# A change to a kernel

A Trainium2 kernel in raw Bass. Each change is traced through the code before it is run; then its result is given, and at the end why.

## The inputs

The reference program's inputs, by name, type and shape:

~~~text
x: float32 [2, 2048, 512]
condB_tauraws: float32 [2]
cond_256: float32 [2, 128]
condB_bn2: float32 [2]
cond_1024: float32 [2, 512]
itok_B_0_30: int32 [2]
itok_B_0_8: int32 [2]
itok_B_0_7: int32 [2]
L0_cond_tau_ctx: float32 []
L0_cond_Wg: float32 [512, 1024]
L0_cond_bg: float32 [512]
L0_cond_Wn1: float32 [128, 512]
L0_cond_bn1: float32 [128]
L0_cond_Wsoma: float32 [512, 512]
L0_cond_bsoma: float32 [512]
L0_cond_Wtemp: float32 [512, 512]
L0_cond_btemp: float32 [512]
L0_cond_Wout: float32 [512, 512]
L0_cond_gamma: float32 [512]
L0_cond_beta: float32 [512]
L1_cond_W: float32 [32, 512, 512]
L1_cond_b: float32 [32, 512]
L2_cond_W1: float32 [10, 512, 128]
L2_cond_b1: float32 [10, 128]
L2_cond_W2: float32 [10, 128, 512]
L2_cond_b2: float32 [10, 512]
L2_cond_gamma: float32 [10, 512]
L2_cond_beta: float32 [10, 512]
L3_cond_weight: float32 [8, 512, 512]
L3_cond_bias: float32 [8, 512]
~~~

## The kernel

This version passes the check below. Parts that the changes do not touch are left out, as marked.

~~~python
from contextlib import ExitStack
import concourse.bass as bass
from concourse import mybir
P = 128
BLK = 512
ALU = mybir.AluOpType
ACT = mybir.ActivationFunctionType
F32 = mybir.dt.float32
F32R = mybir.dt.float32r
I32 = mybir.dt.int32
U16 = mybir.dt.uint16
EPS = 1e-5
def after(engine, semaphore, count):
    if not isinstance(count, int) or count > 0:
        engine.wait_ge(semaphore, count)
def residual_chain_kernel(nc: bass.Bass, t: dict, out: bass.AP):
    B, SEQ, E = t["x"].shape
    NC = E // P
    NBLK = B * SEQ // BLK
    PER_SEQ = SEQ // BLK
    TILES = BLK // P
# ... lines 22 to 24 left out
    LAST = NBLK - 1
    BY_TOKEN = NBLK - 2
    assert NC == 4 and TILES == 4 and D == 2 and B == 2 and H == P and A == P and NBLK == 8
# ... lines 28 to 30 left out
    n_scratch = nc.dram_tensor("n_scratch", (NBLK, P, TILES, E), F32, kind="Internal").ap()
    xt_scratch = nc.dram_tensor("xt_scratch", (NBLK, P, NC, BLK), F32, kind="Internal").ap()
    mod_rows = nc.dram_tensor("mod_scratch", (D, BLK), F32, kind="Internal").ap()
    with ExitStack() as ctx:
# ... lines 35 to 48 left out
        x_pairs, x_planes = sb("x_pairs", [P, NC, BLK]), sb("x_planes", [P, NC, BLK])
# ... lines 50 to 66 left out
        cols = {n: col_all[:, a:a + s] for (n, _), a, s in zip(vectors, firsts, sizes)}
# ... lines 68 to 86 left out
        pt = [ctx.enter_context(nc.psum_tensor(f"pt{i}", [P, 512], F32)) for i in range(2)]
        pc = [ctx.enter_context(nc.psum_tensor(f"pc{i}", [P, 512], F32)) for i in range(2)]
        pm = [ctx.enter_context(nc.psum_tensor(f"pm{i}", [P, 512], F32)) for i in range(4)]
# ... lines 90 to 101 left out
        l1_in = [[sem(f"l1_in{b}{half}") for half in range(2)] for b in range(B)]
        l2_in, l3_in = ([sem(f"{n}{b}") for b in range(B)] for n in ("l2_in", "l3_in"))
        lw_in, b3_in = sem("lw_in"), sem("b3_in")
        yn_in, yx_in = sem("yn_in"), sem("yx_in")
# ... lines 106 to 125 left out
        (y_sum, y_lo, x2_lo, hid_lo, ln2_stats, ln2_mv, x3_sum, x3_lo, out_ready) = (
            sem(n) for n in ("y_sum", "y_lo", "x2_lo", "hid_lo", "ln2_stats", "ln2_mv", "x3_sum", "x3_lo",
                             "out_ready"))
        ln2_rstd, stats_seen = sem("ln2_rstd"), sem("stats_seen")
        l1_hi, l1_lo, l2_hi, l2_lo, l3_hi, l3_lo = (
            sem(n) for n in ("l1_hi", "l1_lo", "l2_hi", "l2_lo", "l3_hi", "l3_lo"))
        l1_eye, l3_eye, l3_turned, bias_done = (sem(n) for n in ("l1_eye", "l3_eye", "l3_turned", "bias_done"))
        def l1_w(b):
            return (wg_h[:, NC:2 * NC, :], wg_l[:, NC:2 * NC, :]) if b == 0 else (wo_h[:, :, :], wo_l[:, :, :])
# ... lines 135 to 142 left out
        l1_raw = [x_planes, stage_b]
        l2_raw = [mod[:, :, :], gate[:, :, :]]
        l3_raw = stage_b[:, :, :]
        def adapter_parts(b):
            return [(l2_raw[b][:, 0, :].rearrange("p (k a) -> p k a", k=NC),) + w1_w(b),
                    (l2_raw[b][:, 1, :],) + w2_w(b)]
        def n_tile(i, k):
            return (x_planes if isinstance(i, int) and i == 1 else x_pairs)[:, k, :]
# ... lines 151 to 162 left out
        def x3_of(j):
            return x_planes if turned_by_pe(j) else stage_b
        pairs16 = x_pairs[:, :, :].rearrange("p k q -> p (k q)").bitcast(U16).rearrange("p (g q) -> p g q", q=BLK)
        planes16 = x_planes[:, :, :].rearrange("p k q -> p (k q)").bitcast(U16).rearrange(
# ... lines 167 to 202 left out
        def turns_y(i):
            return BY_TOKEN <= i + 1 < NBLK
        def l3_bank(j, k):
            if turns_y(j + 2):
# ... lines 207 to 211 left out
        def _(sp):
            def load_weight(n):
                _, src, raw = L0W[n]
# ... lines 215 to 218 left out
                sp.dma_start(raw[:, :, :], src).then_inc(weight_in[n], 16)
# ... lines 220 to 222 left out
            def turn_x(i, ready, count):
                after(sp, ready, count)
                sp.dma_start(pairs16, x_halves[bass.ds(i * BLK, BLK), :], transpose=True).then_inc(x_turned, 16)
            def spread(done):
                for half in range(2):
                    for s in range(2):
                        sp.dma_start(planes16[64 * s:64 * s + 64, :, half, :],
                                     pairs16[half::2, s::2, :]).then_inc(done, 16)
            def spread_x(i, ready, count):
                sp.wait_ge(x_turned, i * 16)
                after(sp, ready, count)
# ... lines 234 to 260 left out
            for (_, src), a, s in zip(vectors, firsts, sizes):
# ... lines 262 to 283 left out
            which = [sp.value_load(idx[0:1, n:n + 1], min_val=0, max_val=m)
                     for n, m in enumerate([31, 31, 9, 9, 7, 7])]
# ... lines 286 to 293 left out
            def load_l1_half(b, half):
                src = t["L1_cond_W"][bass.ds(cat(b), 1)].rearrange("a (k p) o -> p (a k) o", p=P)
                part = slice(2 * half, 2 * half + 2)
                sp.dma_start(l1_raw[b][:, part, :], src[:, part, :]).then_inc(l1_in[b][half], 16)
            def load_l2(b):
                sp.dma_start(l2_raw[b][:, 0, :].rearrange("p (k a) -> p k a", k=NC),
                             t["L2_cond_W1"][bass.ds(lang(b), 1)].rearrange(
                                 "a (k p) h -> p (a k) h", p=P)).then_inc(l2_in[b], 16)
                sp.dma_start(l2_raw[b][:, 1, :], t["L2_cond_W2"][bass.ds(lang(b), 1)].rearrange(
                    "a p o -> (a p) o")).then_inc(l2_in[b], 16)
            def load_l3(b):
                sp.dma_start(l3_raw, t["L3_cond_weight"][bass.ds(subj(b), 1)].rearrange(
                    "a (k p) c -> p (a k) c", p=P)).then_inc(l3_in[b], 16)
            def load_b3(b):
                sp.dma_start(mod[:, b, :], t["L3_cond_bias"][bass.ds(subj(b), 1), :].rearrange(
                    "a c -> (a c)").partition_broadcast(P)).then_inc(b3_in, 16)
            def load_n_half(i, dest, half):
                part = slice(2 * half, 2 * half + 2)
                sp.dma_start(dest, block_of(n_scratch, i)[:, part, :]).then_inc(yn_in, 16)
            def load_xt_half(i, half):
# ... lines 314 to 320 stand in the diff
                sp.wait_ge(y_lo, i * NC)
                for half in range(2):
                    load_xt_half(i, half)
            def store_out(j, k):
                sp.wait_ge(out_ready, j * TILES + k + 1)
                sp.dma_start(tile_of(out_tiles, j, k), out_tile(j, k)).then_inc(out_done[k % 2], 16)
            def move_n2(j):
                sp.wait_ge(n2_squares, j * TILES)
                if j == 1:
                    sp.wait_ge(x3_lo, NC)
                else:
                    sp.wait_ge(n2_scaled, (j - 1) * NC)
                for q in range(4):
                    for a in range(4):
                        part, tok = slice(32 * a, 32 * a + 32), slice(P * a, P * a + P)
                        sp.dma_start(x_planes[32 * q:32 * q + 32, :, tok],
                                     squares_q[part, :, q, :]).then_inc(n2_in, 16)
            turn_n(LAST - 2)
            spread_n(LAST - 2)
            store_xt(LAST)
            with nc.allow_non_contiguous_dma(reason="bias columns, a few hundred words"):
                for b in range(B):
                    sp.dma_start(seq["b1"][:, b, :], cols_of(t["L1_cond_b"], cat(b))).then_inc(lw_in, 16)
                    sp.dma_start(seq["lb1"][:, b, 0:1], cols_of(t["L2_cond_b1"], lang(b))).then_inc(lw_in, 16)
                    for n, src in (("b2", "L2_cond_b2"), ("gamma2", "L2_cond_gamma"), ("beta2", "L2_cond_beta")):
                        sp.dma_start(seq[n][:, b, :], cols_of(t[src], lang(b))).then_inc(lw_in, 16)
            sp.wait_ge(n_spread, (LAST - 1) * 64)
            for half in range(2):
                load_n_half(0, x_pairs[:, 2 * half:2 * half + 2, :], half)
            store_n(LAST - 2)
            load_l1_half(0, 0)
            load_l1_half(0, 1)
# ... lines 353 to 362 stand in the diff
            store_n(LAST - 1)
            sp.wait_ge(temp_hi, NBLK * NC)
            sp.wait_ge(temp_lo, NBLK * NC)
            load_l3(0)
# ... lines 367 to 372 stand in the diff
            load_b3(1)
# ... lines 374 to 385 stand in the diff
            store_out(0, 0)
            load_y(3)
            store_out(0, 1)
            for i in range(2, NBLK):
                move_n2(i - 1)
                if i == 2:
                    load_y(4)
                    store_out(0, 2)
                    store_out(0, 3)
                    continue
                store_out(i - 2, 0)
                store_out(i - 2, 1)
                if i + 2 < NBLK:
                    load_y(i + 2)
                store_out(i - 2, 2)
# ... lines 401 to 404 left out
            for s in range(2):
                sp.wait_ge(out_done[s], 16 * 2 * NBLK)
        @block.gpsimd
        def _(pool):
# ... lines 409 to 417 left out
            for n, src in enumerate(("itok_B_0_30", "itok_B_0_8", "itok_B_0_7")):
                pool.dma_start(idx[0:1, 2 * n:2 * n + 2], t[src].rearrange("(a k) -> a k", a=1)).then_inc(idx_in, 16)
            eps, minus_half, minus_three, half = (const[:, q, :] for q in range(4))
            for c, value in ((eps, EPS), (minus_half, -0.5), (minus_three, -3.0), (half, 0.5)):
                nc.gpsimd.memset(c, value).then_inc(pool_step, 1)
            pool.wait_ge(pool_step, 5)
            def norm_scale(at, j, have_mv, done, between=None):
# ... lines 425 to 427 left out
                nc.gpsimd.tensor_tensor(nbias[:, :], mv[:, :, 0], half, ALU.mult).then_inc(pool_step, 1)
# ... lines 429 to 447 left out
            def norm2_scale(j):
                norm_scale(j * 8 + (5 + NBLK * 8), j, ln2_mv, ln2_rstd)
            def carry_context(i, k):
                pool.wait_ge(ctx_scan, i * NC + NC)
                nc.gpsimd.tensor_tensor(carry[:, 0, :], ctx_t[:, :, BLK - 1],
                                        keep[:, k:k + 1].to_broadcast([P, NC]),
                                        ALU.mult).then_inc(ctx_carry, 1)
            def carry_traces(i, m, k):
                pool.wait_ge(traces, i * (D * NC) + (m + 1) * D)
                nc.gpsimd.tensor_tensor(carry[:, 1:1 + D, m], stage_b[:, m % 2::2, BLK - 1],
                                        keep[:, k:k + 1].to_broadcast([P, D]),
                                        ALU.mult).then_inc(tr_carry, 1)
            def add_eye(chunks, first, eye):
                for q, chunk in enumerate(chunks):
                    o = slice((first + q) * P, (first + q + 1) * P)
                    nc.gpsimd.tensor_tensor(chunk[:, o], chunk[:, o], ident[:, :], ALU.add).then_inc(eye, 1)
            def l1_residual(b):
# ... lines 465 to 473 stand in the diff
            def step(i, first=False, ends=False, last=False):
                k = 0 if ends else 1
                carry_context(i, k)
# ... lines 477 to 486 stand in the diff
                    norm1_scale(i - 1, lambda: carry_traces(i, 2, k))
                carry_traces(i, 3, k)
            pool.wait_ge(setup_v, 4)
            step(0, first=True)
            with pool.Fori(1, PER_SEQ - 1) as i:
                step(i)
            step(PER_SEQ - 1, ends=True)
            with pool.Fori(PER_SEQ, LAST) as i:
                step(i)
            step(LAST, last=True)
# ... lines 497 to 516 stand in the diff
            def product(acc, pairs, start=True, stop=True):
                n = len(pairs)
                for q, (ah, al, bh, bl) in enumerate(pairs):
                    nc.tensor.matmul(acc, ah, bh, start=start and q == 0, stop=False)
                    nc.tensor.matmul(acc, ah, bl, start=False, stop=False)
                    last = nc.tensor.matmul(acc, al, bh, start=False, stop=stop and q == n - 1)
                return last
            def turn(acc, sources, stop=True):
                for q, src in enumerate(sources):
                    last = nc.tensor.matmul(acc[:, q * P:(q + 1) * P], src, ident[:, :], is_transpose=True,
                                            start=(q == 0), stop=stop and (q == 3), skip_group_check=True)
                return last
            def out_cols(m):
                return slice(m * P, (m + 1) * P)
            def prepare(n, chunks):
                pe.wait_ge(weight_in[n], 16)
                raw = L0W[n][2]
                for k in chunks:
# ... lines 535 to 538 left out
                    pieces = ([raw[:, 0, out_cols(q)] for q in range(4)] if n == WN1 else
                              [raw[:, q, out_cols(k)] for q in range(4)])
                    turn(pm[c % 4], pieces).then_inc(w_turned, 1)
            def prepare_behind(lists, m):
                for n, chunks in lists[m]:
                    prepare(n, chunks)
# ... lines 545 to 552 left out
            def of_x(wh, wl, at, o):
                return [(wh[:, at + c, o], wl[:, at + c, o], x_h[:, c, :], x_l[:, c, :]) for c in range(NC)]
            def first_products():
# ... lines 556 to 559 left out
                for q, (ah, al, bh, bl) in enumerate(pairs):
# ... lines 561 to 569 left out
                for q, (ah, al, bh, bl) in enumerate(pairs):
                    last = nc.tensor.matmul(pt[0][:, :], al, bh, start=False, stop=(q == NC - 1))
                last.then_inc(h1_mm, 1)
                pe.wait_ge(xcopy, TILES)
                for q, pair in enumerate(of_x(wg_h, wg_l, NC, out_cols(0))):
                    pe.wait_ge(w_hi, W_BEFORE[WGC] + q + 1)
                    pe.wait_ge(w_lo, W_BEFORE[WGC] + q + 1)
                    last = product(u_bank[0][:, :], [pair], start=(q == 0), stop=(q == NC - 1))
                last.then_inc(u_mm, 1)
# ... lines 579 to 610 left out
            def temp_product(j, chunks):
                for c in chunks:
                    pe.wait_ge(temp_hi, j * NC + (c + 1))
                    pe.wait_ge(temp_lo, j * NC + (c + 1))
                    for m in range(NC):
# ... lines 616 to 620 left out
                        last = nc.tensor.matmul(pm[m][:, :], wt_l[:, c, o], t_h[:, c, :], start=False,
                                                stop=(c == NC - 1))
                        if c == NC - 1:
                            last.then_inc(wt_mm, 1)
            def out_product(j, k):
                tok = out_cols(k)
                for c in range(NC):
# ... lines 628 to 630 left out
                    last = product(pm[k][:, :], [(s_h[:, c, tok], s_l[:, c, tok], wo_h[:, c, :], wo_l[:, c, :])],
                                   start=(c == 0), stop=(c == NC - 1))
                last.then_inc(wo_mm, 1)
# ... lines 634 to 684 left out
            with pe.Fori(2, NBLK) as i:
# ... lines 686 to 692 left out
            def turn_y(i, c):
                if c == 0:
                    pe.wait_ge(yn_in, i * 32 + 32)
                    pe.wait_ge(out_ready, (i - 3) * TILES)
                if c >= 2:
                    pe.wait_ge(y_sum, i * NC + (c - 1))
                turn(pt[c % 2], [n_tile(i, k)[:, out_cols(c)] for k in range(TILES)]).then_inc(ty_done, 1)
            def l1_product(i, b, m):
# ... lines 701 to 709 left out
                wh, wl = l1_w(b)
                product(l1_bank(i, m)[:, :], of_x(wh, wl, 0, out_cols(m))).then_inc(l1_mm, 1)
            def w1_product(i, b):
                pe.wait_ge(l2_hi, b * 2 + 2)
                pe.wait_ge(l2_lo, b * 2 + 2)
                pe.wait_ge(x2_hi, i * NC + NC - 1)
                pe.wait_ge(x2_lo, i * NC + NC - 1)
                wh, wl = w1_w(b)
                c_h, c_l = x2_parts_of(i)
                pairs = [(wh[:, c, :], wl[:, c, :], c_h[:, c, :], c_l[:, c, :]) for c in range(NC)]
# ... lines 720 to 724 left out
            def xx_product(i, b, k):
# ... lines 726 to 730 left out
                if k < 3 and i >= 2 and turns_y(i):
                    pe.wait_ge(out_ready, (i - 2) * TILES + k + 1)
                tok = out_cols(k)
                turn(pm[k], [x2_of(i)[:, c, tok] for c in range(NC)], stop=False)
                wh, wl = w2_w(b)
                hh, hl = h_h[:, tok], h_l[:, tok]
                nc.tensor.matmul(pm[k][:, :], hh, wh, start=False, stop=False, skip_group_check=True)
                nc.tensor.matmul(pm[k][:, :], hl, wh, start=False, stop=False, skip_group_check=True)
                nc.tensor.matmul(pm[k][:, :], hh, wl, start=False, stop=True,
                                 skip_group_check=True).then_inc(xx_mm, 1)
            def turn_n2(j):
                pe.wait_ge(n2_act, n2_acts(j))
                pe.wait_ge(n2_dve, 2 if j == 0 else 4)
                for c in range(NC):
                    turn(n2_bank(j, c), [stage_a[:, k, out_cols(c)] for k in range(TILES)]).then_inc(tn_done, 1)
            def l3_tile(j, k):
                b = j // PER_SEQ
                if turns_y(j + 2) and k < 3:
                    pe.wait_ge(n2_act, n2_acts(j + 1))
                elif turns_y(j + 2):
                    pe.wait_ge(y_sum, (j + 3) * NC + 3)
# ... lines 752 to 757 stand in the diff
                wh, wl = l3_w(b)
                ch, cl = x3_parts_of(j)
                for c in range(NC):
                    if k == 0:
                        pe.wait_ge(x3_hi, j * NC + c + 1)
                        pe.wait_ge(x3_lo, j * NC + c + 1)
                    last = product(l3_bank(j, k)[:, :], [(ch[:, c, tok], cl[:, c, tok], wh[:, c, :], wl[:, c, :])],
                                   start=(c == 0), stop=(c == NC - 1))
                last.then_inc(l3_mm, 1)
            def first_step2():
                for m in range(1, NC):
                    l1_product(1, 0, m)
                turn_n2(0)
                w1_product(1, 0)
                pe.wait_ge(l3_hi, NC)
                pe.wait_ge(l3_lo, NC)
# ... lines 774 to 793 left out
            def step2(i):
                b = i // PER_SEQ
                l1_product(i, b, 0)
                l1_product(i, b, 1)
                if turns_y(i):
# ... lines 799 to 802 left out
                if turns_y(i):
# ... lines 804 to 812 left out
            def last_blocks():
# ... lines 814 to 818 left out
                wh, wl = l3_w(1)
                for c in range(NC):
                    pe.wait_ge(x3_hi, LAST * NC + c + 1)
                    pe.wait_ge(x3_lo, LAST * NC + c + 1)
                    for k in range(TILES):
                        if c == 0:
                            pe.wait_ge(out_ready, (LAST - 1) * TILES + k + 1)
                        tok, bank = out_cols(k), l3_bank(LAST, k)
                        nc.tensor.matmul(bank[:, :], t_h[:, c, tok], wh[:, c, :], start=(c == 0), stop=False)
                        nc.tensor.matmul(bank[:, :], t_h[:, c, tok], wl[:, c, :], start=False, stop=False)
                        last = nc.tensor.matmul(bank[:, :], t_l[:, c, tok], wh[:, c, :], start=False,
                                                stop=(c == NC - 1))
                        if c == NC - 1:
                            last.then_inc(l3_mm, 1)
            temp_product(LAST, range(NC))
            pe.wait_ge(l1_hi, NC)
            pe.wait_ge(l1_lo, NC)
            pe.wait_ge(soma_g, NBLK * NC)
# ... lines 837 to 856 left out
            pe.wait_ge(l1_hi, 2 * NC)
            pe.wait_ge(l1_lo, 2 * NC)
            for i in range(PER_SEQ, NBLK):
# ... lines 860 to 862 left out
        def _(act):
            def prepare(n, chunks):
                for k in chunks:
                    c = W_BEFORE[n] + k
                    hi, _ = w_dest(n, k)
                    act.wait_ge(w_turned, c + 1)
                    nc.scalar.activation(hi, pm[c % 4][:, :], ACT.Identity, scale=W_SCALE[n]).then_inc(w_hi, 1)
            def prepare_behind(lists, m):
                for n, chunks in lists[m]:
                    prepare(n, chunks)
# ... lines 873 to 951 left out
            def linear_hi(b, chunks):
                for k in chunks:
                    act.wait_ge(l1_eye, b * NC + k + 1)
                    nc.scalar.activation(l1_w(b)[0][:, k, :], l1_raw[b][:, k, :], ACT.Identity).then_inc(l1_hi, 1)
            def traces_part(i, last=False):
                z_tanh(i, 0)
                z_tanh(i, 1)
                if last:
                    act.wait_ge(u_mm, NBLK * NC)
# ... lines 961 to 964 left out
                if not last:
# ... lines 966 to 968 left out
                if not last:
                    weave_x(i + 1, 2)
                soma_gelu(i, 0)
                if not last:
# ... lines 973 to 980 left out
                if not last:
                    for c in range(NC):
                        x_hi_part(i + 1, c)
            def step(i, last=False):
# ... lines 985 to 992 left out
                traces_part(i, last)
# ... lines 994 to 1037 left out
            with act.Fori(2, LAST) as i:
                step(i)
            step(LAST, last=True)
            def adapter_hi(b):
                act.wait_ge(l2_in[b], 32)
                for raw, wh, _ in adapter_parts(b):
                    nc.scalar.activation(wh, raw, ACT.Identity).then_inc(l2_hi, 1)
# ... lines 1045 to 1047 left out
            def y_hi_part(i, c):
                act.wait_ge(y_sum, i * NC + (c + 1))
                if c == 0:
                    after(act, l1_mm, i * NC)
                nc.scalar.activation(x_h[:, c, :], ctx_t[:, c, :], ACT.Identity,
                                     bias=cols["beta"][:, c:c + 1]).then_inc(y_hi, 1)
            def x2_parts(i, m):
                b = i // PER_SEQ
                act.wait_ge(l1_mm, i * NC + (m + 1))
                after(act, w1_mm, i)
                nc.scalar.activation(x2_parts_of(i)[0][:, m, :], l1_bank(i, m)[:, :], ACT.Identity,
                                     bias=seq["b1"][:, b, m:m + 1])
                if i >= 2:
                    act.wait_ge(xx_mm, (i - 1) * TILES)
                    act.wait_ge(x3_sum, (i - 1) * NC)
                nc.scalar.activation(x2_of(i)[:, m, :], l1_bank(i, m)[:, :], ACT.Identity,
                                     bias=seq["b1b2"][:, b, m:m + 1]).then_inc(x2_hi, 1)
            def x3_hi_part(j, m):
                if j == LAST - 1:
                    act.wait_ge(w1_mm, NBLK)
# ... lines 1068 to 1070 left out
                bias = {"bias": seq["beta_b2"][:, j // PER_SEQ, m:m + 1]} if turned_by_pe(j) else {}
                nc.scalar.activation(x3_parts_of(j)[0][:, m, :], x3_of(j)[:, m, :], ACT.Identity,
                                     **bias).then_inc(x3_hi, 1)
            def scale_n2(j, m):
                b = j // PER_SEQ
                act.wait_ge(n2_in, j * 256)
                nc.scalar.activation(stage_b[:, m, :].rearrange("p (k a i) -> p k a i", k=TILES, a=4),
                                     x_planes[:, m, :].rearrange("p (a k i) -> p k a i", k=TILES, a=4), ACT.Identity,
                                     bias=seq["beta_b2"][:, b, m:m + 1],
                                     scale=seq["gamma2"][:, b, m:m + 1]).then_inc(n2_scaled, 1)
            def relu_part(i):
                act.wait_ge(w1_mm, i + 1)
                after(act, hid_lo, i)
                nc.scalar.activation(h1[:, :], l1_bank(i, 0)[:, :], ACT.Relu,
                                     bias=seq["lb1"][:, i // PER_SEQ, 0:1]).then_inc(relu_done, 1)
                act.wait_ge(relu_done, i + 1)
                after(act, xx_mm, i * TILES)
                nc.scalar.activation(h_h[:, :], h1[:, :], ACT.Identity).then_inc(hid_hi, 1)
            def normalise(j, k):
                act.wait_ge(ln2_rstd, j + 1)
                if j == 1:
                    act.wait_ge(tn_done, NC)
                elif j >= 2:
                    act.wait_ge(n2_squares, (j - 1) * TILES)
                nc.scalar.activation(stage_a[:, k, :], pm[k][:, :], ACT.Identity, bias=nbias[:, k:k + 1],
                                     scale=rstd[:, k:k + 1]).then_inc(n2_act, 1)
            def step2(i):
# ... lines 1098 to 1119 stand in the diff
            for c in range(NC):
                y_hi_part(0, c)
            gates(LAST)
            act.wait_ge(bias_done, 1)
            x2_parts(0, 0)
            x2_parts(0, 1)
            subject_hi(0, 0, pt[0])
            subject_hi(0, 1, pt[1])
            adapter_hi(0)
            x2_parts(0, 2)
            x2_parts(0, 3)
            for c in range(NC):
                y_hi_part(1, c)
            subject_hi(0, 2, pt[0])
            subject_hi(0, 3, pt[1])
            relu_part(0)
            for k in range(TILES):
                normalise1(LAST, k)
            linear_hi(1, range(NC))
            x2_parts(1, 0)
            x2_parts(1, 1)
            act.wait_ge(n_out, 16 * NBLK)
            normalise(0, 0)
            normalise(0, 1)
            x2_parts(1, 2)
            x2_parts(1, 3)
            for m in range(NC):
                x3_hi_part(0, m)
            relu_part(1)
            for c in range(NC):
# ... lines 1150 to 1155 stand in the diff
                x3_hi_part(LAST - 1, m)
            normalise(LAST, 0)
            normalise(LAST, 1)
            for m in range(NC):
                x3_hi_part(LAST, m)
        @block.vector
        def _(dve):
            def f32(ap):
                return ap.bitcast(F32)
            def prepare(n, chunks):
                for k in chunks:
                    c = W_BEFORE[n] + k
                    hi, lo = w_dest(n, k)
                    dve.wait_ge(w_hi, c + 1)
                    nc.vector.scalar_tensor_tensor(lo, pm[c % 4][:, :], W_SCALE[n], f32(hi), ALU.mult,
                                                   ALU.subtract).then_inc(w_lo, 1)
            def prepare_behind(lists, m):
                for n, chunks in lists[m]:
                    prepare(n, chunks)
            def x_lo_part(k):
                tok = slice(k * P, (k + 1) * P)
                dve.wait_ge(xcopy, k + 1)
                nc.vector.tensor_tensor(x_l[:, :, tok], x_t[:, :, tok], f32(x_h[:, :, tok]),
                                        ALU.subtract).then_inc(xlo, 1)
            def x_lo_chunk(i, c):
                dve.wait_ge(xcopy, i * NC + (c + 1))
                nc.vector.tensor_tensor(x_l[:, c, :], x_t[:, c, :], f32(x_h[:, c, :]), ALU.subtract).then_inc(xlo, 1)
# ... lines 1183 to 1188 left out
            def hidden_lo(i):
                dve.wait_ge(h1_hi, i + 1)
                after(dve, mod_mm, i)
                nc.vector.tensor_tensor(h_l[:, :], h1[:, :], f32(h_h[:, :]), ALU.subtract).then_inc(h1_lo, 1)
# ... lines 1193 to 1197 left out
            def gated_soma_lo(j, m):
                after(dve, wo_mm, j * TILES)
                dve.wait_ge(s_hi, j * NC + (m + 1))
                nc.vector.tensor_tensor(s_l[:, m, :], gate[:, m % 2, :], f32(s_h[:, m, :]),
                                        ALU.subtract).then_inc(s_lo, 1)
# ... lines 1203 to 1223 left out
            def modulate(i, m):
# ... lines 1225 to 1228 left out
                for d, tr in enumerate((tr0, tr1)):
                    nc.vector.scalar_tensor_tensor(tr[:, m % 2, :], mod[:, d, :], w_blend[:, d, m:m + 1],
                                                   ctx_t[:, m, :], ALU.mult, ALU.mult).then_inc(prods, 1)
            def scan_traces(i, m):
                for d, tr in enumerate((tr0, tr1)):
# ... lines 1234 to 1242 left out
            def temporal_lo(i, m):
                after(dve, wt_mm, i * NC)
                dve.wait_ge(temp_hi, i * NC + (m + 1))
                nc.vector.tensor_tensor(t_l[:, m, :], tr0[:, m % 2, :], f32(t_h[:, m, :]),
                                        ALU.subtract).then_inc(temp_lo, 1)
            def norm_stats(j, k):
                dve.wait_ge(wo_mm, j * TILES + (k + 1))
                nc.vector.bn_stats(stats[:, k, :], pm[k][:, :]).then_inc(ln_stats, 1)
                dve.wait_ge(ln_stats, j * TILES + (k + 1))
                dve.sem_inc(stats_seen, 1)
                nc.vector.bn_aggr(mv[:, k, :], stats[:, k, :]).then_inc(ln_mv, 1)
            def y_sum_part(i, c, turned=False):
                if c == 0:
                    dve.wait_ge(yx_in, i * 32 + 32)
                if turned:
                    dve.wait_ge(ty_done, i * NC + (c + 1 - BY_TOKEN * NC))
                elif c == 0:
                    dve.wait_ge(yn_in, i * 32 + 32)
# ... lines 1261 to 1266 stand in the diff
                modulate(i, 0)
                gate_sum(i, 1)
                scan_traces(i, 0)
                gate_sum(i, 2)
                gate_x(i, 1)
                modulate(i, 1)
                blend_traces(i, 0)
                gate_sum(i, 3)
                scan_traces(i, 1)
                temporal_lo(i, 0)
                norm_stats(i - 1, 0)
                gate_x(i, 2)
                modulate(i, 2)
                blend_traces(i, 1)
                norm_stats(i - 1, 1)
                norm_stats(i - 1, 2)
                norm_stats(i - 1, 3)
                scan_traces(i, 2)
                temporal_lo(i, 1)
                gate_x(i, 3)
                modulate(i, 3)
                blend_traces(i, 2)
                scan_traces(i, 3)
                temporal_lo(i, 2)
                if last:
# ... lines 1292 to 1297 stand in the diff
                        x_lo_chunk(i + 1, c)
            def step(i, last=False):
                gates(i - 1, lambda: hidden_lo(i))
                for c in range(NC):
                    scan_context(i, c)
                traces_part(i, last)
            nc.vector.memset(keep[:, :], 1.0).then_inc(setup_v, 1)
            nc.vector.memset(carry[:, :, :], 0.0).then_inc(setup_v, 1)
            nc.vector.memset(col_two[:, :], 2.0).then_inc(setup_v, 1)
            dve.wait_ge(setup_v, 3)
            nc.vector.memset(keep[:, 0:1], 0.0).then_inc(setup_v, 1)
            for k in range(TILES):
                x_lo_part(k)
            prepare(WN1, [0])
            prepare(WGC, range(NC))
            hidden_lo(0)
            dve.wait_ge(rows_copied, 1)
            dve.wait_ge(wide_in, 16 * 3)
            for d in range(D):
                nc.vector.tensor_tensor(dblend[:, d, :], blend[:, d, :], blend[:, 1 - d, :],
                                        ALU.subtract).then_inc(setup_v, 1)
# ... lines 1319 to 1328 left out
            nc.vector.tensor_tensor(wn2_l[:, :], col_wn2[:, :], f32(wn2_h[:, :]), ALU.subtract).then_inc(consts_v, 1)
# ... lines 1330 to 1370 left out
            with dve.Fori(2, LAST) as i:
                step(i)
            step(LAST, last=True)
            def biases():
                dve.wait_ge(lw_in, 16 * 5 * B)
                nc.vector.tensor_tensor(seq["b1b2"][:, :, :], seq["b1"][:, :, :], seq["b2"][:, :, :], ALU.add)
                nc.vector.tensor_tensor(seq["beta_b2"][:, :, :], seq["beta2"][:, :, :], seq["b2"][:, :, :],
                                        ALU.subtract).then_inc(bias_done, 1)
            def subject_lo(b, k, bank):
                dve.wait_ge(l3_hi, b * NC + k + 1)
                wh, wl = l3_w(b)
                nc.vector.tensor_tensor(wl[:, k, :], bank[:, :], f32(wh[:, k, :]),
                                        ALU.subtract).then_inc(l3_lo, 1)
            def y_lo_part(i, c):
                dve.wait_ge(y_hi, i * NC + (c + 1))
                nc.vector.scalar_tensor_tensor(x_l[:, c, :], ctx_t[:, c, :], cols["beta"][:, c:c + 1],
                                               f32(x_h[:, c, :]), ALU.add, ALU.subtract).then_inc(y_lo, 1)
            def x2_lo_part(i, m):
                after(dve, w1_mm, i)
                dve.wait_ge(x2_hi, i * NC + (m + 1))
                c_h, c_l = x2_parts_of(i)
                nc.vector.scalar_tensor_tensor(c_l[:, m, :], l1_bank(i, m)[:, :], seq["b1"][:, i // PER_SEQ, m:m + 1],
                                               f32(c_h[:, m, :]), ALU.add, ALU.subtract).then_inc(x2_lo, 1)
            def x3_sum_part(j, m):
                dve.wait_ge(x2_hi, j * NC + (m + 1))
                if turned_by_pe(j):
                    dve.wait_ge(tn_done, (0 if j == 0 else NC) + (m + 1))
                    after(dve, n2_scaled, 0 if j == 0 else (LAST - 1) * NC)
                    nc.vector.scalar_tensor_tensor(x_planes[:, m, :], n2_bank(j, m)[:, :],
                                                   seq["gamma2"][:, j // PER_SEQ, m:m + 1], x2_of(j)[:, m, :],
                                                   ALU.mult, ALU.add).then_inc(x3_sum, 1)
                else:
                    dve.wait_ge(n2_scaled, (j - 1) * NC + (m + 1))
                    nc.vector.tensor_tensor(stage_b[:, m, :], stage_b[:, m, :], x2_of(j)[:, m, :],
                                            ALU.add).then_inc(x3_sum, 1)
            def x3_lo_part(j, m):
                if j != LAST - 1:
                    after(dve, l3_mm, (min(j, LAST - 1)) * TILES)
                dve.wait_ge(x3_hi, j * NC + (m + 1))
                c_h, c_l = x3_parts_of(j)
                if turned_by_pe(j):
                    nc.vector.scalar_tensor_tensor(c_l[:, m, :], x_planes[:, m, :],
                                                   seq["beta_b2"][:, j // PER_SEQ, m:m + 1],
                                                   f32(c_h[:, m, :]), ALU.add, ALU.subtract).then_inc(x3_lo, 1)
                else:
                    nc.vector.tensor_tensor(c_l[:, m, :], stage_b[:, m, :], f32(c_h[:, m, :]),
                                            ALU.subtract).then_inc(x3_lo, 1)
            def hid_lo_part(i):
                dve.wait_ge(hid_hi, i + 1)
                nc.vector.tensor_tensor(h_l[:, :], h1[:, :], f32(h_h[:, :]), ALU.subtract).then_inc(hid_lo, 1)
            def output(j, k):
# ... lines 1422 to 1424 left out
                nc.vector.tensor_tensor(out_tile(j, k), l3_bank(j, k)[:, :], mod[:, j // PER_SEQ, :],
                                        ALU.add).then_inc(out_ready, 1)
            def norm2_stats(i, k):
                dve.wait_ge(xx_mm, i * TILES + (k + 1))
                nc.vector.bn_stats(stats[:, k, :], pm[k][:, :]).then_inc(ln2_stats, 1)
                dve.wait_ge(ln2_stats, i * TILES + (k + 1))
                dve.sem_inc(stats_seen, 1)
                nc.vector.bn_aggr(mv[:, k, :], stats[:, k, :]).then_inc(ln2_mv, 1)
            def normalise(j, k):
                dve.wait_ge(ln2_rstd, j + 1)
                after(dve, n2_squares, 0 if j == 0 else (LAST - 1) * TILES)
                nc.vector.tensor_scalar(stage_a[:, k, :], pm[k][:, :], rstd[:, k:k + 1], nbias[:, k:k + 1],
                                        ALU.mult, ALU.add).then_inc(n2_dve, 1)
            def turn_squares(j, k):
                dve.wait_ge(n2_act, n2_acts(j - 1) + k + 1)
                if j == 1:
                    dve.wait_ge(l3_turned, 2 * NC)
                else:
# ... lines 1443 to 1496 stand in the diff
            x2_lo_part(0, 1)
            subject_lo(0, 0, pt[0])
# ... lines 1499 to 1507 stand in the diff
            x2_lo_part(0, 3)
            for c in range(NC):
                y_lo_part(1, c)
            subject_lo(0, 2, pt[0])
# ... lines 1512 to 1518 stand in the diff
            dve.wait_ge(n_out, 16 * NBLK)
            dve.wait_ge(b3_in, 16 * B)
            x2_lo_part(1, 1)
            normalise(0, 2)
            normalise(0, 3)
            x2_lo_part(1, 2)
            x3_sum_part(0, 0)
            x3_sum_part(0, 1)
            x2_lo_part(1, 3)
            x3_lo_part(0, 0)
            x3_lo_part(0, 1)
            x3_sum_part(0, 2)
            x3_sum_part(0, 3)
# ... lines 1532 to 1553 stand in the diff
            normalise(LAST, 3)
            output(LAST - 1, 0)
            output(LAST - 1, 1)
            x3_sum_part(LAST, 0)
            x3_sum_part(LAST, 1)
            x3_lo_part(LAST, 0)
            x3_sum_part(LAST, 2)
            x3_lo_part(LAST, 1)
            x3_sum_part(LAST, 3)
            x3_lo_part(LAST, 2)
            x3_lo_part(LAST, 3)
            output(LAST - 1, 2)
            output(LAST - 1, 3)
            for k in range(TILES):
                output(LAST, k)
_INS = ['x', 'condB_tauraws', 'cond_256', 'condB_bn2', 'cond_1024', 'itok_B_0_30', 'itok_B_0_8', 'itok_B_0_7',
# ... lines 1570 to 1591 left out
~~~

## The check

Each version is built for the chip and then run in the instruction-level simulator with its race detector on. The run must end, and the outputs must be finite and agree with the reference within bounds. A version can fail by a data race, a semaphore race, a deadlock, NaN or inf, wrong values, a read of memory that it has not written, or a refusal by the build. The simulator fills memory that was never written with NaN and refuses most reads of bytes that still belong to an earlier tile. The race detector takes semaphore waits and drains, with what follows from them, as order. Queue order serves between TensorE's matmuls and transposes, except in the row-tile case below; on another engine it does not order a compute instruction's write after an earlier compute instruction's read, whatever the distance. It also counts as data races, when nothing orders them, two engines on one PSUM bank and 32-partition quadrant, reads included; two matmuls from different row tiles of one tiling mode into one bank and quadrant; and two Pool instructions in which different Q7 cores both read or both write the same 16 partitions, the cores being counted from each operand's start partition. A wait on an engine's compute instruction covers its earlier compute instructions. Most reads of SBUF or PSUM bytes last written under another tensor's name are refused, padding included.

## Change 1, to the kernel above

~~~diff
--- before.py
+++ after.py
@@ -314,7 +314,7 @@
                 part = slice(2 * half, 2 * half + 2)
                 sp.dma_start(ctx_t[:, part, :], block_of(xt_scratch, i)[:, part, :]).then_inc(yx_in, 16)
             def load_y(i):
-                sp.wait_ge(y_sum, i * NC)
+                sp.wait_ge(y_sum, i * NC if i != 2 else NC + 1)
                 sp.wait_ge(n_out, i * 16 + 16)
                 for half in range(2):
                     load_n_half(i, x_pairs[:, 2 * half:2 * half + 2, :], half)
@@ -353,10 +353,6 @@
             sp.wait_ge(xt_out, NBLK * 16)
             sp.wait_ge(prods, (LAST * NC + 2) * D)
             load_xt_half(0, 0)
-            sp.wait_ge(l1_hi, NC)
-            sp.wait_ge(l1_lo, NC)
-            for half in range(2):
-                load_n_half(1, x_planes[:, 2 * half:2 * half + 2, :], half)
             sp.wait_ge(prods, (LAST * NC + 4) * D)
             load_xt_half(0, 1)
             load_l2(0)
@@ -367,6 +363,10 @@
             sp.wait_ge(y_lo, NC)
             load_xt_half(1, 0)
             load_xt_half(1, 1)
+            sp.wait_ge(l1_hi, NC)
+            sp.wait_ge(l1_lo, NC)
+            for half in range(2):
+                load_n_half(1, x_planes[:, 2 * half:2 * half + 2, :], half)
             sp.wait_ge(l2_hi, 2)
             sp.wait_ge(l2_lo, 2)
             load_b3(0)
@@ -374,12 +374,12 @@
             sp.wait_ge(l3_turned, NC)
             load_l1_half(1, 0)
             load_l1_half(1, 1)
+            load_y(2)
             store_n(LAST)
             def second_l3():
                 sp.wait_ge(l1_hi, 2 * NC)
                 sp.wait_ge(l1_lo, 2 * NC)
                 load_l3(1)
-            load_y(2)
             second_l3()
             sp.wait_ge(s_lo, NBLK * NC)
             load_l2(1)
@@ -465,9 +465,9 @@
                 for half in range(2):
                     pool.wait_ge(l1_in[b][half], 16)
                     add_eye([l1_raw[b][:, 2 * half + q, :] for q in range(2)], 2 * half, l1_eye)
-            def linear_lo(b, chunks=range(NC)):
+            def linear_lo(b):
                 wh, wl = l1_w(b)
-                for k in chunks:
+                for k in range(NC):
                     pool.wait_ge(l1_hi, b * NC + k + 1)
                     nc.gpsimd.tensor_tensor(wl[:, k, :], l1_raw[b][:, k, :], wh[:, k, :].bitcast(F32),
                                             ALU.subtract).then_inc(l1_lo, 1)
@@ -477,10 +477,7 @@
                 carry_traces(i, 0, k)
                 if last:
                     l1_residual(0)
-                    linear_lo(0, (0, 1))
                 carry_traces(i, 1, k)
-                if last:
-                    linear_lo(0, (2, 3))
                 if first:
                     carry_traces(i, 2, k)
                 else:
@@ -497,20 +494,13 @@
             def l3_residual(b):
                 pool.wait_ge(l3_in[b], 16)
                 add_eye([l3_raw[:, q, :] for q in range(NC)], 0, l3_eye)
-            def adapter_lo(b):
-                for n, (raw, wh, wl) in enumerate(adapter_parts(b)):
-                    pool.wait_ge(l2_hi, b * 2 + n + 1)
-                    nc.gpsimd.tensor_tensor(wl, raw, wh.bitcast(F32), ALU.subtract).then_inc(l2_lo, 1)
             l3_residual(0)
             norm1_scale(LAST)
             l1_residual(1)
             norm2_scale(0)
             linear_lo(1)
             l3_residual(1)
-            with pool.Fori(1, PER_SEQ) as j:
-                norm2_scale(j)
-            adapter_lo(1)
-            with pool.Fori(PER_SEQ, NBLK) as j:
+            with pool.Fori(1, NBLK) as j:
                 norm2_scale(j)
         @block.tensor
         def _(pe):
@@ -752,6 +742,8 @@
                 elif j == LAST - 1 and k >= 2:
                     pe.wait_ge(n2_act, n2_acts(LAST))
                     pe.wait_ge(n2_dve, 4)
+                elif j == LAST - 1 and k == 0:
+                    pe.wait_ge(out_ready, j * TILES - 1)
                 else:
                     after(pe, out_ready, j * TILES + max(k - 1, 0))
                 tok = out_cols(k)
@@ -1098,22 +1090,17 @@
                 if i >= 3:
                     for m in range(NC):
                         x3_hi_part(i - 2, m)
+                x2_parts(i, 0)
                 normalise(i - 1, 0)
+                x2_parts(i, 1)
                 normalise(i - 1, 1)
-                x2_parts(i, 0)
                 normalise(i - 1, 2)
+                x2_parts(i, 2)
                 normalise(i - 1, 3)
-                x2_parts(i, 1)
-                if i == PER_SEQ - 1:
-                    adapter_hi(1)
-                x2_parts(i, 2)
-                if i < LAST:
-                    y_hi_part(i + 1, 0)
-                    y_hi_part(i + 1, 1)
                 x2_parts(i, 3)
                 if i < LAST:
-                    y_hi_part(i + 1, 2)
-                    y_hi_part(i + 1, 3)
+                    for c in range(NC):
+                        y_hi_part(i + 1, c)
                 relu_part(i)
                 for m in range(NC):
                     scale_n2(i - 1, m)
@@ -1150,6 +1137,7 @@
                 y_hi_part(2, c)
             for k in range(NC):
                 subject_hi(1, k, pc[k % 2])
+            adapter_hi(1)
             for i in range(2, NBLK):
                 step2(i)
             for m in range(NC):
@@ -1261,6 +1249,12 @@
                 n = pt[c % 2][:, :] if turned else n_tile(i, c)
                 nc.vector.scalar_tensor_tensor(ctx_t[:, c, :], n, cols["gamma"][:, c:c + 1],
                                                ctx_t[:, c, :], ALU.mult, ALU.add).then_inc(y_sum, 1)
+            def first_linear_lo(chunks):
+                for k in chunks:
+                    dve.wait_ge(l1_hi, k + 1)
+                    wh, wl = l1_w(0)
+                    nc.vector.tensor_tensor(wl[:, k, :], l1_raw[0][:, k, :], f32(wh[:, k, :]),
+                                            ALU.subtract).then_inc(l1_lo, 1)
             def traces_part(i, last=False):
                 gate_sum(i, 0)
                 gate_x(i, 0)
@@ -1292,6 +1286,8 @@
                     y_sum_part(0, 0)
                     y_sum_part(0, 1)
                 blend_traces(i, 3)
+                if last:
+                    first_linear_lo((0, 1))
                 temporal_lo(i, 3)
                 if not last:
                     for c in range(NC):
@@ -1443,54 +1439,63 @@
                     dve.wait_ge(x3_lo, j * NC)
                 nc.vector.transpose(squares[:, :, k, :], stage_a[:, k, :].rearrange("p (f i) -> p f i", i=32)
                                     ).then_inc(n2_squares, 1)
+            def adapter_lo(b):
+                for n, (raw, wh, wl) in enumerate(adapter_parts(b)):
+                    dve.wait_ge(l2_hi, b * 2 + n + 1)
+                    nc.vector.tensor_tensor(wl, raw, f32(wh), ALU.subtract).then_inc(l2_lo, 1)
             def step2(i):
                 j = i - 2
+                turned, more = turns_y(i), i < LAST
                 if j >= 1:
                     for m in range(NC):
                         x3_lo_part(j, m)
+                x2_lo_part(i, 0)
                 turn_squares(i - 1, 0)
+                if more and not turned:
+                    y_sum_part(i + 1, 0)
+                x2_lo_part(i, 1)
+                if more and not turned:
+                    y_sum_part(i + 1, 1)
+                    y_sum_part(i + 1, 2)
+                if turned:
+                    y_sum_part(i + 1, 0, True)
+                    y_sum_part(i + 1, 1, True)
                 turn_squares(i - 1, 1)
-                x2_lo_part(i, 0)
                 turn_squares(i - 1, 2)
+                x2_lo_part(i, 2)
                 turn_squares(i - 1, 3)
-                x2_lo_part(i, 1)
-                if i < LAST:
-                    y_sum_part(i + 1, 0, turns_y(i))
-                    y_sum_part(i + 1, 1, turns_y(i))
-                x2_lo_part(i, 2)
-                if i < LAST and not turns_y(i):
-                    y_sum_part(i + 1, 2)
+                if more and not turned:
                     y_sum_part(i + 1, 3)
                 x2_lo_part(i, 3)
-                if i < LAST and turns_y(i):
+                if turned:
                     y_sum_part(i + 1, 2, True)
                     y_sum_part(i + 1, 3, True)
-                if i < LAST:
-                    y_lo_part(i + 1, 0)
-                    y_lo_part(i + 1, 1)
+                if more:
+                    for c in range(NC):
+                        y_lo_part(i + 1, c)
                 output(j, 2 if j == 0 else 0)
-                if i < LAST:
-                    y_lo_part(i + 1, 2)
-                    y_lo_part(i + 1, 3)
                 hid_lo_part(i)
-                x3_sum_part(i - 1, 0)
-                x3_sum_part(i - 1, 1)
                 output(j, 3 if j == 0 else 1)
-                x3_sum_part(i - 1, 2)
-                x3_sum_part(i - 1, 3)
                 if i == LAST:
                     for m in range(NC):
-                        x3_lo_part(LAST - 1, m)
+                        x3_sum_part(i - 1, m)
                 if j > 0:
                     output(j, 2)
                 for k in range(TILES):
                     norm2_stats(i, k)
+                if i < LAST:
+                    for m in range(NC):
+                        x3_sum_part(i - 1, m)
+                else:
+                    for m in range(NC):
+                        x3_lo_part(i - 1, m)
                 if j > 0:
                     output(j, 3)
             y_sum_part(0, 2)
             y_sum_part(0, 3)
             for c in range(NC):
                 y_lo_part(0, c)
+            first_linear_lo((2, 3))
             biases()
             gates(LAST)
             x2_lo_part(0, 0)
@@ -1499,9 +1504,7 @@
             subject_lo(0, 1, pt[1])
             norm_stats(LAST, 0)
             norm_stats(LAST, 1)
-            for n, (raw, wh, wl) in enumerate(adapter_parts(0)):
-                dve.wait_ge(l2_hi, n + 1)
-                nc.vector.tensor_tensor(wl, raw, f32(wh), ALU.subtract).then_inc(l2_lo, 1)
+            adapter_lo(0)
             for c in range(NC):
                 y_sum_part(1, c)
             x2_lo_part(0, 2)
@@ -1512,7 +1515,10 @@
             subject_lo(0, 3, pt[1])
             norm_stats(LAST, 2)
             norm_stats(LAST, 3)
+            for c in range(3):
+                y_sum_part(2, c)
             hid_lo_part(0)
+            y_sum_part(2, 3)
             for k in range(TILES):
                 norm2_stats(0, k)
             x2_lo_part(1, 0)
@@ -1532,22 +1538,17 @@
             x3_lo_part(0, 2)
             x3_lo_part(0, 3)
             hid_lo_part(1)
-            y_sum_part(2, 0)
-            y_sum_part(2, 1)
+            for c in range(NC):
+                y_lo_part(2, c)
             output(0, 0)
-            y_sum_part(2, 2)
-            y_sum_part(2, 3)
-            y_lo_part(2, 0)
-            y_lo_part(2, 1)
             output(0, 1)
             subject_lo(1, 0, pc[0])
             subject_lo(1, 1, pc[1])
-            y_lo_part(2, 2)
-            y_lo_part(2, 3)
             for k in range(TILES):
                 norm2_stats(1, k)
             subject_lo(1, 2, pc[0])
             subject_lo(1, 3, pc[1])
+            adapter_lo(1)
             for i in range(2, NBLK):
                 step2(i)
             normalise(LAST, 2)
~~~

### Trace

1. Inventory.
- SP: `load_y(2)` waits `y_sum` 5 instead of 8. The n load of block 1 into `x_planes` goes behind its xt load. `load_y(2)` goes ahead of `store_n(LAST)`.
- Pool: loses `linear_lo(0)` and `adapter_lo(1)`. The two norm2 loops become one.
- PE: `l3_tile(6, 0)` waits `out_ready` 23 instead of 24.
- ACT: `x2_parts` and `normalise` interleave differently, `y_hi_part` follows `x2_parts(i, 3)`, and `adapter_hi(1)` runs before `step2(2)`.
- DVE: gains `first_linear_lo` and `adapter_lo`. `y_sum`, `y_lo`, `x3_sum` and `turn_squares` change places.

2. Can `y_sum` 5 let block 2 overwrite live data? `load_y` writes `x_pairs`, which holds block 0. Its readers are `y_sum_part(0, c)`, done at count 4. Block 1 is in `x_planes` by `n_tile`. Count 5 also says that `y_sum_part(1, 0)` passed its `yn_in` wait of 64, so the next 32 increments cannot help meet that wait. The xt half still waits `y_lo` 8. The later value, `load_y(3)`, is 12. Closed.

3. `x_planes` and the delayed n load. The write still follows `l1_hi` 4 and `l1_lo` 4, the last reads of `l1_raw[0]`. At that point SP has also waited `y_lo` 4, so `yn_in` 32 was consumed before the second pair of halves. `y_sum_part(1, 0)` needs 64 and `yx_in` 64. Both loads are issued once DVE has finished `y_lo(0)` and `first_linear_lo((2, 3))`, and both stand earlier in the DVE stream.

4. `first_linear_lo` on DVE. It writes `wg_l[:, NC:2*NC]`, formerly read by PE's u products. `dve.wait_ge(l1_hi, k + 1)` follows ACT's increment, and ACT has passed `act.wait_ge(u_mm, NBLK * NC)` in the last trip. The exact place of `linear_hi(0, ...)` is left out. The old Pool writer took the same `l1_hi` edge. The read of `l1_raw[0]` is ordered after `add_eye`, through `l1_eye` and `l1_hi`.

5. Does `l1_lo` now have two producers that mix? DVE gives 1 to 4, Pool gives 5 to 8. Pool's fifth needs `l1_hi` 5, hence `l1_eye` 5, hence `load_l1_half(1, 0)`. SP issues that after `l1_lo` 4. Thus only DVE's four meet the wait of 4, and the increments are chained.

6. Does `first_linear_lo` close a cycle? PE waits `l1_lo` 4 after `temp_product(LAST, ...)`. The last two now come after `y_lo(0)`, which needs `y_hi(0)`, which follows ACT's last step. That step needs the temporal products, which PE issues before the `l1_lo` wait. `gates(LAST)` on ACT comes after `y_hi(0)`. The first two stand before `temporal_lo(LAST, 3)`; the printed ACT wait is on u products right after `z_tanh(i, 1)`, and those need no temporal lo. No cycle in the printed lines.

7. `y_sum_part(2, c)` before `hid_lo_part(0)`. It needs `load_y(2)`. SP ahead of it waits `l2_lo` 2 (DVE `adapter_lo(0)`, earlier), `l3_turned` 4 (implied by `subject_lo(0, 3)`, earlier), `y_sum` 5, `n_out` 48 and `y_lo` 8 (`y_lo_part(1, c)`, earlier). None depends on `hid_lo`. The write to `ctx_t` follows the DMA, which followed `y_lo` 8 and thereby `y_hi` 8.

8. `store_n(LAST)` is later. Readers of its completion wait `n_out` 128: ACT before `normalise(0, 0)`, DVE before `normalise(0, 2)`, SP in `load_y(7)`. `load_y(2)` does not need it: `y_hi_part(1, c)` stands before `normalise1(LAST, k)` on ACT. `second_l3` still comes after.

9. Adapter 1. `adapter_hi(1)` waits `l2_in[1]` 32. `load_l2(1)` follows `second_l3` and `s_lo` 32, before any `store_out`, so no loop through outputs. The raw half is `gate`, free at `s_lo` 32. The destinations `w1_w(1)` and `w2_w(1)` are defined in left-out lines; layer 0 products are over by then, but whether they share bytes with anything else cannot be settled. `l2_lo` 3 and 4 come from DVE as 1 and 2 do.

10. ACT `step2(i)`, trip i = 2: `x2_parts(2, 0)` waits `xx_mm` 4 and `x3_sum` 4, both block 0, already made. Middle trip i = 4: it waits `x3_sum` 12, i.e. block 2, now issued by DVE after `norm2_stats(3)`. Those need `xx_mm` 16, which needs `hid_lo` 4, already issued. `x3_sum(2)` needs `n2_scaled` from ACT's end of step 3. No loop. The two `x2_of` buffers keep their guard.

11. Turned trips i = 5, 6. `l3_tile(j, k)` for k < 3 waits all of `normalise(i - 1)`. PE issues `l1_product` 0 and 1 first, so `x2_parts(i, 1)` ahead of `normalise(i - 1, 1)` can finish. All normalises precede `x2_parts(i, 2)`, so an l3 tile placed before `l1_product(i, 2)` is served. `y_sum_part(i + 1, 0, True)` follows `x2_lo(i, 1)`; `turn_y(6, 0)` waits `out_ready` 12, finished by `output(2, 3)` in trip 4.

12. `stage_b`: `scale_n2(i - 1, m)` overwrites what `x3_lo_part(i - 2)` read. The chain is x3_lo, then `turn_squares(i - 1, 3)`, `n2_squares`, SP's `move_n2`, `n2_in`, ACT. DVE still issues `x3_lo` before every `turn_squares`. Closed by the wait covering earlier instructions.

13. Last trip, `l3_tile(6, 0)` at `out_ready` 23. DVE order in `step2(7)` is `output(5, 2)` (23), `norm2_stats(7)`, `x3_lo(6)`, `output(5, 3)` (24). Is bank (6, 0) still read by `output(5, 3)`? The general rule `j * TILES + max(k - 1, 0)` gives 24 for k = 1 and 25 for k = 2, the pattern of two alternating banks: k = 0 replaces tile (5, 2), k = 1 replaces (5, 3). Then 23 is exact. The bank expression itself is left out. PE's k = 1 keeps 24.

14. DVE's `x3_lo(6)` before `output(5, 3)` waits `x3_hi` from ACT after its step 7. That needs `w1_mm` 8 and `x3_sum(6)`, issued before `output(5, 2)`. `x3_sum(6)` needs `n2_scaled` 24, `n2_in` 1536, `n2_squares` 24, all produced earlier in the trip. SP reaches `move_n2(6)` after `store_out(4, 3)`, whose `output(4, 3)` ended trip 6.

15. The non-turned `y_sum_part(i + 1, ...)` before `turn_squares(i - 1, 1)`: `load_y(i + 1)` is issued in SP's trip i - 1 behind `store_out(i - 3, 1)` (for i = 2, ahead of SP's loop behind `store_out(0, 0)`), so trip i squares are not required. `y_lo_part` follows `y_hi_part`, guarded by `l1_mm` (i + 1) * 4.

16. Weighing: every count that was loosened covers the last reader, and moved work follows its producers. The riskiest new access is PE's write to the bank of `l3_tile(6, 0)`, closed by `out_ready` 23 under the two-bank pattern; the residue of doubt is that bank map and the adapter destinations. The forecast is a pass.

Verdict before the run: it passes the check (chance of passing: 77 in 100).

### Result

The version passed the check. It also gave the right result on a Trainium2 chip.

## Why change 1 passed

A near version failed with a semaphore race:

~~~text
SemaphoreRace: SP (I-380) increments semaphore 131:yn_in from 64 to 80 and is not ordered after DVE (I-5296)'s wait for it >= 64, which can be met by SP (I-353) (incremented it to 48), SP (I-354) (incremented it to 64) and also by SP (I-354) (incremented it to 64) and this update: on hardware the wait may pass after either.
~~~

From that version to this one:

~~~diff
--- before.py
+++ after.py
@@ -315,5 +315,5 @@
                 sp.dma_start(ctx_t[:, part, :], block_of(xt_scratch, i)[:, part, :]).then_inc(yx_in, 16)
             def load_y(i):
-                sp.wait_ge(y_sum, i * NC if i != 2 else NC)
+                sp.wait_ge(y_sum, i * NC if i != 2 else NC + 1)
                 sp.wait_ge(n_out, i * 16 + 16)
                 for half in range(2):
@@ -1446,9 +1446,5 @@
             def step2(i):
                 j = i - 2
-                y_sums = [] if i == LAST else [lambda c=c: y_sum_part(i + 1, c, turns_y(i)) for c in range(NC)]
-                def y_next(count):
-                    for _ in range(count):
-                        if y_sums:
-                            y_sums.pop(0)()
+                turned, more = turns_y(i), i < LAST
                 if j >= 1:
                     for m in range(NC):
@@ -1456,17 +1452,24 @@
                 x2_lo_part(i, 0)
                 turn_squares(i - 1, 0)
-                if not turns_y(i):
-                    y_next(1)
+                if more and not turned:
+                    y_sum_part(i + 1, 0)
                 x2_lo_part(i, 1)
-                y_next(2)
+                if more and not turned:
+                    y_sum_part(i + 1, 1)
+                    y_sum_part(i + 1, 2)
+                if turned:
+                    y_sum_part(i + 1, 0, True)
+                    y_sum_part(i + 1, 1, True)
                 turn_squares(i - 1, 1)
                 turn_squares(i - 1, 2)
                 x2_lo_part(i, 2)
                 turn_squares(i - 1, 3)
-                if not turns_y(i):
-                    y_next(1)
+                if more and not turned:
+                    y_sum_part(i + 1, 3)
                 x2_lo_part(i, 3)
-                y_next(2)
-                if i < LAST:
+                if turned:
+                    y_sum_part(i + 1, 2, True)
+                    y_sum_part(i + 1, 3, True)
+                if more:
                     for c in range(NC):
                         y_lo_part(i + 1, c)
~~~

The tightest place is `load_y(2)`. `y_sum_part(1, 0)` waits `yn_in` at `i * 32 + 32`, which is 64, and `load_y(2)` adds to the same semaphore. The line that holds it is `sp.wait_ge(y_sum, i * NC if i != 2 else NC + 1)`. Count 5 can only come from `y_sum_part(1, 0)`, which stands behind that wait, so the increment from 64 to 80 is ordered after it.

The near version waited for 4. That count comes from `y_sum_part(0, 3)` and proves only that block 0 has left `x_pairs`. The data were therefore free, but the DVE wait for 64 might not have passed. The message says this: SP I-380 "is not ordered after DVE (I-5296)'s wait for it >= 64". The other waits ahead of it on SP do not help: `y_lo` 4 and `l2_lo` 2 are met by DVE work placed before `y_sum_part(1, 0)`. The `y_lo` wait of 8 comes only after the `yn_in` loads.

The deciding rule, that an increment must be ordered after a wait it could also meet or after the increments that the wait counted, comes from the message. The Trainium skill page on DMA supports it: DMA completions arrive engine by engine, and two in flight on one semaphore can meet a wait before the first has landed. The rewritten `step2` in the near diff issues the same DVE order and does not bear on the fault.

The trace in hindsight. The forecast was right, and step 2 decided it: it saw that count 5 also proves the `yn_in` wait of 64 passed, exactly what the near version lacked.

Step 11 is false where it says "All normalises precede `x2_parts(i, 2)`": the new ACT order puts `normalise(i - 1, 3)` after `x2_parts(i, 2)`. Its conclusion, that an l3 tile placed before `l1_product(i, 2)` is served, does not follow if `n2_acts` counts all four, a definition left out. The pass shows that the PE order does not deadlock.

Steps 4, 6, 9, 11 and 13 leaned on left-out lines; the two-bank map in 13 was inferred. The run settles, for the simulator's checks, the adapter destinations and `out_ready` 23.

To carry over. When a buffer-free wait is loosened before a DMA that increments a shared semaphore, check that every earlier wait on that semaphore is proved to have passed, or the increments it counted to have been made, not only that the buffer has been read.
